# Two-layer network: state-space scan with routed experts, then attention with experts

A Trainium2 kernel in raw Bass, and a series of changes to it. Each change is traced through the code, then its result is given.

`build` records instructions on five lanes: `pe`, `act`, `dve`, `pool` and `sp`. `Lane.do` appends an instruction that adds 1 to the lane's semaphore and returns a mark, and each mark handed to a later call becomes a `wait_ge` on the lane that needs it, unless that lane has already waited for as high a count. `stage1` takes 2048 tokens in four chunks of 512: `prolog` normalises, projects, convolves and gates a chunk with SiLU written through tanh, a loop of 128 steps runs the scans, and `epilog`, `gates` and `ffn` finish the chunk as generators, pulled between the steps except for the last chunk, which runs after the loop. `stage3` projects and convolves queries and keys, passes them through DRAM scratch into `KS` and `QZ`, and runs attention and a second expert layer. PSUM banks are handed on through marks such as `b7` and `f6`, and `meet` makes every lane wait for all the others.

## The inputs

The reference program's inputs, by name, type and shape:

~~~text
L0_attn_x: float32 [1, 2048, 128]
L0_attn_in_proj_w: float32 [128, 512]
L0_attn_conv_w: float32 [256, 1, 4]
L0_attn_conv_b: float32 [256]
L0_attn_x_proj_w: float32 [256, 33]
L0_attn_dt_w: float32 [1, 256]
L0_attn_dt_b: float32 [256]
L0_attn_A_log: float32 [256, 16]
L0_attn_D_param: float32 [256]
L0_attn_out_proj_w: float32 [256, 128]
L0_ffn_shared_w1: float32 [512, 128]
L0_ffn_shared_w2: float32 [128, 512]
L0_ffn_experts_w1: float32 [8, 512, 128]
L0_ffn_experts_w2: float32 [8, 128, 512]
L0_ffn_gate_w: float32 [8, 128]
L1_attn_Wq_w: float32 [128, 128]
L1_attn_Wq_b: float32 [128]
L1_attn_Wk_w: float32 [128, 128]
L1_attn_Wk_b: float32 [128]
L1_attn_Wv_w: float32 [128, 128]
L1_attn_Wv_b: float32 [128]
L1_attn_convq_w: float32 [128, 128, 3]
L1_attn_convq_b: float32 [128]
L1_attn_convk_w: float32 [128, 128, 3]
L1_attn_convk_b: float32 [128]
L1_attn_qproj_w: float32 [128, 256]
L1_attn_qproj_b: float32 [128]
L1_attn_kproj_w: float32 [128, 256]
L1_attn_kproj_b: float32 [128]
L1_attn_tau1_w: float32 [256, 1, 3]
L1_attn_tau1_b: float32 [256]
L1_attn_tau2_w: float32 [16, 256, 1]
L1_attn_tau2_b: float32 [16]
L1_attn_del1_w: float32 [256, 1, 3]
L1_attn_del1_b: float32 [256]
L1_attn_del2_w: float32 [16, 256, 1]
L1_attn_del2_b: float32 [16]
L1_attn_out_w: float32 [128, 128]
L1_attn_out_b: float32 [128]
L1_ffn_W1: float32 [8, 128, 512]
L1_ffn_b1: float32 [8, 512]
L1_ffn_W2: float32 [8, 512, 128]
L1_ffn_b2: float32 [8, 128]
~~~

## The kernel

This version passes the check below. Parts that the changes do not touch are left out, as marked.

~~~python
from contextlib import ExitStack
import concourse.bass as bass
import numpy as np
from concourse import mybir
ALU = mybir.AluOpType
ACT = mybir.ActivationFunctionType
AX = mybir.AxisListType
F32 = mybir.dt.float32
BF16 = mybir.dt.bfloat16
T = 2048
NB = T // 128
NE = 8
NH = 16
TQ = 1024
E20 = float(np.float32(np.exp(20.0)))
LEAD = 0.002037716592261226
PAIRS = [(2.303017180067723, 0.5212684734404347), (1.7051292196135144, 1.388852113778505),
         (0.7105420929209361, 1.7893626000831488), (-0.34221934465336235, 1.5852768471090855),
         (-1.0774327183153332, 0.8401208583996678)]
class Lane:
    def __init__(self, name, sem):
        self.name, self.sem, self.count, self.seen, self.items = name, sem, 0, {}, []
    def wait(self, *marks):
        for m in marks:
            if m is None:
                continue
            if isinstance(m, list):
                self.wait(*m)
                continue
            sem, value = m
            if self.seen.get(sem.name, 0) < value:
                self.seen[sem.name] = value
                self.items.append(lambda e, s=sem, v=value: e.wait_ge(s, v))
    def do(self, fn, *marks):
        self.wait(*marks)
        self.count += 1
        self.items.append(lambda e, s=self.sem: fn(e).then_inc(s, 1))
        return (self.sem, self.count)
    def quiet(self, fn, *marks):
        self.wait(*marks)
        self.items.append(lambda e: fn(e))
    def play(self, e):
        for item in self.items:
            item(e)
def iter_chain(*gens):
    for g in gens:
        yield from g
class Loads:
    def __init__(self, sem):
        self.sem, self.count = sem, 0
    def start(self, lane, out, in_, *marks):
        lane.wait(*marks)
        self.count += 16
        lane.items.append(lambda e: e.dma_start(out, in_).then_inc(self.sem, 16))
    def mark(self):
        return (self.sem, self.count)
def build(nc, A, out):
    with ExitStack() as ctx:
        def sem(name):
            return ctx.enter_context(nc.semaphore(name))
# ... lines 61 to 63 left out
        def sb(name, shape, dt=F32, stack=ctx):
            return stack.enter_context(nc.sbuf_tensor(name, shape, dt))
        def loads(name):
            return Loads(sem(name))
        def scratch(name, shape, dt):
            return nc.dram_tensor(name, shape, dt, kind="Internal").ap()
        PS = ctx.enter_context(nc.psum_tensor("PS", [128, 8, 512], F32))
        def bank(i, n=1):
            return PS[:, i, :] if n == 1 else PS[:, i:i + n, :].rearrange("p a b -> p (a b)")
        def meet():
            marks = [(x.sem, x.count) for x in lanes if x.count]
            for x in lanes:
                x.wait(*marks)
        x_tok = sb("x_tok", [128, NB, 128])
        xnT = sb("xnT", [128, T + 2])
        XN = xnT[:, 1:T + 1]
        ident = sb("ident", [128, 128])
        identb = sb("identb", [128, 128], BF16)
        cst = sb("cst", [128, 5])
        st6 = sb("st6", [128, NB, 6])
        mv = sb("mv", [128, NB, 2])
        rstd = sb("rstd", [128, NB])
        mhalf = sb("mhalf", [128, NB])
        d_x = loads("d_x")
        d_a = loads("d_a")
        d_f = loads("d_f")
        xv = A["L0_attn_x"].rearrange("o (b p) d -> p (o b) d", p=128)
        d_x.start(sp, x_tok[:, :, :], xv)
        c0 = pool.do(lambda e: e.memset(ident[:, :], 0.0))
        c1 = pool.do(lambda e: e.affine_select(out=ident[:, :], in_=ident[:, :], compare_op=ALU.not_equal, fill=1.0,
                                               base=0, pattern=[[-1, 128]], channel_multiplier=1), c0)
        for i, (re_, _) in enumerate(PAIRS):
            c5 = pool.do(lambda e, i=i, re_=re_: e.memset(cst[:, i:i + 1], -re_))
        c2 = pool.do(lambda e: e.memset(mhalf[:, :], -0.5))
        c3 = dve.do(lambda e: e.memset(xnT[:, 0:1], 0.0))
        c4 = dve.do(lambda e: e.memset(xnT[:, T + 1:T + 2], 0.0))
        c_const = [c1, c2, c3, c4]
        def mm(o, l, r, start, stop, *marks, sig=False):
            f = pe.do if sig else pe.quiet
            return f(lambda e: e.matmul(o, l, r, start=start, stop=stop), *marks)
        W = {nm: sb("w_" + nm + "1", [128, 128]) for nm in ("Wq", "Wk", "Wv", "out")}
        W.update({nm: sb("w_" + nm, [128, 3, 128]) for nm in ("convq", "convk")})
        W.update({nm: sb("w_" + nm, [128, 2, 128]) for nm in ("qproj", "kproj")})
        cols = sb("cols", [128, 8])
# ... lines 108 to 125 left out
        def stage1(ph):
            def sa(name, shape, dt=F32):
                return sb(name, shape, dt, ph)
# ... lines 129 to 143 left out
            C = 512
            NA, NR, NW, NP = 6, 3, 5, 4
# ... lines 146 to 155 left out
            U = [sa(f"U{i}", [128, 2, C]) for i in range(3)]
            ZS = [sa(f"ZS{i}", [128, 2, C]) for i in range(2)]
            DL = [sa(f"DL{i}", [128, 2, C]) for i in range(2)]
            DU = [sa(f"DU{i}", [128, 2, C]) for i in range(2)]
# ... lines 160 to 166 left out
            TH = [sa(f"TH{i}", [128, C])[:, :] for i in range(4)]
            HB = [sa(f"HB{i}", [128, C])[:, :] for i in range(8)]
# ... lines 169 to 173 left out
            G = sa("G", [128, 4, 8])
# ... lines 175 to 186 left out
            d_f.start(sp, f_w1[:, 1:9, :], A["L0_ffn_experts_w1"].rearrange("e d h -> d e h"))
            d_f.start(sp, f_w2[:, 0, :, :], A["L0_ffn_shared_w2"].rearrange("(k p) d -> p k d", p=128))
            for x in range(8):
                d_f.start(sp, f_w2[:, 1 + x, :, :], A["L0_ffn_experts_w2"][x].rearrange("(k p) d -> p k d", p=128))
            wa, wf = d_a.mark(), d_f.mark()
            load_weights()
            for w in (w_cv[:, :, :].rearrange("p g k -> p (g k)"), w_cb[:, :]):
                mw = dve.do(lambda e, w=w: e.tensor_scalar(w, w, 0.5, None, ALU.mult), wa)
            z0 = dve.do(lambda e: e.memset(xin[:, :, 0:3], 0.0))
            mA = act.do(lambda e: e.activation(Am[:, :], w_al[:, :, :].rearrange("p g n -> p (g n)"), ACT.Exp), wa)
            mA = act.do(lambda e: e.mul(Am[:, :], Am[:, :], -1.0), mA)
            b7 = [None]
            P = {}
            def norm(tc, xn, st, mark, bk, bfree_, free_xn):
                b0 = 4 * tc
                for b in range(4):
                    m = dve.do(lambda e, b=b: e.bn_stats(st6[:, st + b, :], x_tok[:, b0 + b, :]), mark)
                yield
                for b in range(4):
                    m2 = dve.do(lambda e, b=b: e.bn_aggr(mv[:, st + b, :], st6[:, st + b, :]), m)
                m = dve.do(lambda e: e.tensor_scalar(rstd[:, st:st + 4], mv[:, st:st + 4, 1], 1e-5, None, ALU.add), m2)
                m = pool.do(lambda e: e.tensor_tensor(rstd[:, st:st + 4], rstd[:, st:st + 4], mhalf[:, 0:4], ALU.pow),
                            m, c2)
                yield
                yield
                for b in range(4):
                    n = dve.do(lambda e, b=b: e.tensor_scalar(xn[:, b, :], x_tok[:, b0 + b, :],
                                                              mv[:, st + b, 0:1], rstd[:, st + b:st + b + 1],
                                                              ALU.subtract, ALU.mult), m, free_xn)
                yield
                for b in range(4):
                    t = pe.do(lambda e, b=b: e.transpose(bank(bk)[:, b * 128:(b + 1) * 128], xn[:, b, :],
                                                         ident[:, :]), n, bfree_[0], c1)
                m = act.do(lambda e: e.activation(XN[:, 512 * tc:512 * tc + 512], bank(bk), ACT.Copy), t)
                bfree_[0] = m
                yield
                return m, t
            pm = dict(s16=None, cv=None, xin=None, row=None, vv=None, yy=None, pp=None, sr=None, xn=None)
            def prolog(tc):
# ... lines 226 to 228 left out
                if tc:
                    for g in range(2):
                        z = dve.do(lambda e, g=g: e.tensor_copy(xin[:, g, 0:3], xin[:, g, C:C + 3]), pm["cv"])
                else:
                    z = z0
                mc = []
                for g in range(2):
                    t = mm(bank(7), w_in[:, 128 * g:128 * g + 128], XN[:, ts], True, True, wa, ln, b7[0], sig=True)
                    b7[0] = act.do(lambda e, g=g: e.activation(xin[:, g, 3:3 + C], bank(7), ACT.Copy), t, pm["cv"], z)
                    yield
                    m = dve.do(lambda e, g=g: e.tensor_scalar(cv[:, g, :], xin[:, g, 0:C], w_cv[:, g, 0:1],
                                                              w_cb[:, g:g + 1], ALU.mult, ALU.add),
                               b7[0], z, mw, pm["silu"] if tc else None, pm["pp"])
                    for j in range(1, 4):
                        yield
                        m = dve.do(lambda e, g=g, j=j: e.scalar_tensor_tensor(
                            out=cv[:, g, :], in0=xin[:, g, j:j + C], scalar=w_cv[:, g, j:j + 1], in1=cv[:, g, :],
                            op0=ALU.mult, op1=ALU.add), m)
                    mc.append(m)
                pm["cv"] = m
                yield
                mu = []
                for g in range(2):
                    m = act.do(lambda e, g=g: e.activation(Ux[:, g, :], cv[:, g, :], ACT.Tanh), mc[g],
                               P.get(("u", tc - 3)))
                    yield
                    mu.append(dve.do(lambda e, g=g: e.scalar_tensor_tensor(
                        out=Ux[:, g, :], in0=Ux[:, g, :], scalar=1.0, in1=cv[:, g, :], op0=ALU.add, op1=ALU.mult), m))
                pm["silu"] = mu[-1]
                for g in range(2):
                    t = mm(bank(7), w_in[:, 256 + 128 * g:384 + 128 * g], XN[:, ts], True, True, b7[0], sig=True)
                    m = act.do(lambda e, g=g: e.activation(Zx[:, g, :], bank(7), ACT.Tanh, scale=0.5), t,
                               P.get(("z", tc - 2)))
                    yield
                    b7[0] = dve.do(lambda e, g=g: e.scalar_tensor_tensor(
                        out=Zx[:, g, :], in0=Zx[:, g, :], scalar=1.0, in1=bank(7), op0=ALU.add, op1=ALU.mult), m)
                P["in", tc] = t
                P["mz", tc] = b7[0]
                yield
                for g in range(2):
                    t = mm(bank(7)[0:33, :], w_xp[:, g, :], Ux[:, g, :], g == 0, g == 1, mu[g], b7[0], sig=(g == 1))
                mr = act.do(lambda e: e.activation(row[0:33, :], bank(7)[0:33, :], ACT.Copy), t, pm["row"])
                b7[0] = mr
                yield
                sp3 = [Sx[32 * k:32 * k + 32, :] for k in range(3)]
# ... lines 274 to 283 left out
                for g in range(2):
                    t = mm(bank(7), w_dt[32:33, 128 * g:128 * g + 128], row[32:33, :], True, True, mr, b7[0], sig=True)
                    v1 = act.do(lambda e, g=g: e.activation(vv[:, :], bank(7), ACT.Identity, bias=w_db[:, g:g + 1]),
                                t, pm["vv"])
                    v2 = act.do(lambda e, g=g: e.activation(yy, bank(7), ACT.Abs, bias=w_db[:, g:g + 1]), t,
                                pm["yy"], mu)
                    b7[0] = v2
                    v2 = act.do(lambda e: e.activation(yy, yy, ACT.Exp, scale=-1.0), v2)
                    yield
                    m = dve.do(lambda e: e.tensor_scalar(pp_, yy, LEAD, None, ALU.mult), v2, pm["pp"], mu)
                    for i, (_, im) in enumerate(PAIRS):
                        mq = act.do(lambda e, i=i: e.activation(sq[i % 2], yy, ACT.Square, bias=cst[:, i:i + 1]), v2,
                                    fsq[i % 2], pm["xn"], c5)
                        yield
                        m = fsq[i % 2] = dve.do(lambda e, i=i, im=im: e.scalar_tensor_tensor(
                            out=pp_, in0=sq[i % 2], scalar=im * im, in1=pp_, op0=ALU.add, op1=ALU.mult), m, mq)
                        yield
                    pm["yy"] = m
                    m = dve.do(lambda e, g=g: e.scalar_tensor_tensor(out=Dx[:, g, :], in0=vv[:, :], scalar=0.0,
                                                                     in1=pp_, op0=ALU.max, op1=ALU.add), m, v1,
                               P.get(("dlr", tc - 2)))
                    pm["vv"] = pm["pp"] = m
                    P["dl", tc].append(m)
                    P["du", tc].append(pool.do(lambda e, g=g: e.tensor_tensor(Vx[:, g, :], Dx[:, g, :], Ux[:, g, :],
                                                                              ALU.mult), m, mu[g],
                                               P.get(("dur", tc - 2))))
                    yield
                pm["row"] = [t, m3]
                pm["xn"] = [pm["xn"], fsq[1]]
            def spread_row(dst, k, rhs, marks, row_):
                t = mm(bank(2 + k), sel[:, row_, :], rhs, True, True, bc23[k], c_sel, *marks, sig=True)
                return t
            bc23 = [None, None]
            fa, fr_, fw, fp, fB, fC = [None] * NA, [None] * NR, [None] * NW, [None] * NP, [None] * 3, [None] * 3
            NS = 128
            Mx = {}
            hm = {}
            yev = [None, None]
            def at_(k):
                tc, r = divmod(k, 32)
                return tc, r // 2, r % 2
# ... lines 325 to 350 left out
            def scanP(k):
                a, r, p = ab[k % NA], rb[k % NR], pb[k % NP]
                Mx["p", k] = dve.do(lambda e: e.tensor_tensor_scan(out=p, data0=a, data1=r, initial=0.0, op0=ALU.mult,
                                                                   op1=ALU.max), Mx["a", k], Mx["r", k], fp[k % NP])
                fr_[k % NR] = Mx["p", k]
            def mulW(k):
                w, p = wb[k % NW], pb[k % NP]
                Mx["w", k] = dve.do(lambda e: e.scalar_tensor_tensor(out=w, in0=p, scalar=1.0, in1=w, op0=ALU.min,
                                                                     op1=ALU.mult), Mx["p", k], Mx["w", k])
# ... lines 360 to 368 left out
            def partD(k):
                tc, n, g = at_(k)
                i = (k // 2) % 3
                w, p = wb[k % NW], pb[k % NP]
                c = 16 * g + n
                m = pool.do(lambda e: e.tensor_tensor(w, p, Cb[i], ALU.mult), Mx["x", k], Mx["C", k])
                fC[i] = m
                fp[k % NP] = m
                if tc < 3:
                    hm[c] = pool.do(lambda e: e.tensor_copy(hl[:, c:c + 1], p[:, C - 1:C]), Mx["x", k])
                    fp[k % NP] = hm[c]
                Mx["c", k] = m
            def partE(k):
                tc, n, g = at_(k)
                t = mm(bank(g), ident[:, :], wb[k % NW], n == 0, n == 15, Mx["c", k], yev[g], sig=True)
                fw[k % NW] = t
                late.append((k, t))
            late = []
            def collect():
                while late:
                    k, t = late.pop(0)
                    tc, n, g = at_(k)
                    if n < 15:
                        continue
                    Ux = U[tc % 3]
                    m = dve.do(lambda e: e.scalar_tensor_tensor(out=Ux[:, g, :], in0=Ux[:, g, :],
                                                                scalar=w_D[:, g:g + 1], in1=bank(g),
                                                                op0=ALU.mult, op1=ALU.add), t, P["du", tc][g])
                    yev[g] = m
                    P["y", tc, g] = m
            def epilog(tc):
                Ux, Zx = U[tc % 3], ZS[tc % 2]
                for g in range(2):
                    m = dve.do(lambda e, g=g: e.scalar_tensor_tensor(out=Ux[:, g, :], in0=Ux[:, g, :], scalar=0.5,
                                                                     in1=Zx[:, g, :], op0=ALU.mult, op1=ALU.mult),
                               P["y", tc, g], P["mz", tc])
                P["z", tc] = m
                yield
                for j in range(4):
                    tb = slice(128 * j, 128 * j + 128)
                    for g in range(2):
                        t = mm(bank(6)[:, 128 * j:128 * j + 128], Ux[:, g, tb], w_out[:, g, :], g == 0, g == 1,
                               m, f6[0], sig=True)
                P["u", tc] = t
                yield
                yield
                yield
                xs = x_tok[:, 4 * tc:4 * tc + 4, :].rearrange("p b d -> p (b d)")
                m = dve.do(lambda e: e.tensor_tensor(xs, xs, bank(6), ALU.add), t)
                f6[0] = m
                yield
                ln, em["xn"] = yield from norm(tc, xn2, 8 + 4 * (tc % 2), [m, P["in", tc]], 6, f6, em["xn"])
                em["ln"] = ln
                for b in range(4):
                    t = mm(bank(6)[:, 8 * b:8 * b + 8], XN[:, 512 * tc + 128 * b:512 * tc + 128 * b + 128], f_g[:, :],
                           True, True, wf, ln, sig=True)
                yield
                f6[0] = dve.do(lambda e: e.tensor_copy(lg[:, :, :].rearrange("p b x -> p (b x)"), bank(6)[:, 0:32]), t)
                yield
            def gates(tc):
                m = f6[0]
                def bc(v):
                    return v.unsqueeze(2).to_broadcast([128, 4, 8])
                def first_max(src, mv_, onehot, m):
                    m = dve.do(lambda e: e.tensor_reduce(mv_, src, AX.X, ALU.max), m)
                    m = dve.do(lambda e: e.tensor_tensor(tmp[:, :, :], src, bc(mv_), ALU.is_equal), m)
                    yield
                    m = dve.do(lambda e: e.tensor_tensor(tmp[:, :, :], tmp[:, :, :], rank[:, :, :], ALU.mult), m, rk)
                    m = dve.do(lambda e: e.tensor_reduce(mx[:, 2, :], tmp[:, :, :], AX.X, ALU.max), m)
                    yield
                    return dve.do(lambda e: e.tensor_tensor(onehot, tmp[:, :, :], bc(mx[:, 2, :]), ALU.is_equal), m)
                m = yield from first_max(lg[:, :, :], mx[:, 0, :], oh[:, :, :], m)
                m = dve.do(lambda e: e.scalar_tensor_tensor(out=lg[:, :, :], in0=oh[:, :, :], scalar=-3.0e38,
                                                            in1=lg[:, :, :], op0=ALU.mult, op1=ALU.add), m)
                m = yield from first_max(lg[:, :, :], mx[:, 1, :], G[:, :, :], [m, em["G"]] if em["G"] else m)
                m = dve.do(lambda e: e.tensor_tensor(mx[:, 2, :], mx[:, 1, :], mx[:, 0, :], ALU.subtract), m)
                yield
                m = act.do(lambda e: e.activation(mx[:, 2, :], mx[:, 2, :], ACT.Exp), m)
                yield
                m = dve.do(lambda e: e.tensor_scalar(mx[:, 3, :], mx[:, 2, :], 2.0, 2.0, ALU.mult, ALU.add), m)
                m = dve.do(lambda e: e.reciprocal(mx[:, 3, :], mx[:, 3, :]), m)
                m = dve.do(lambda e: e.tensor_tensor(mx[:, 2, :], mx[:, 2, :], mx[:, 3, :], ALU.mult), m)
                yield
                m = dve.do(lambda e: e.tensor_tensor(oh[:, :, :], oh[:, :, :], bc(mx[:, 3, :]), ALU.mult), m)
                m = dve.do(lambda e: e.tensor_tensor(G[:, :, :], G[:, :, :], bc(mx[:, 2, :]), ALU.mult), m)
                m = dve.do(lambda e: e.tensor_tensor(G[:, :, :], G[:, :, :], oh[:, :, :], ALU.add), m)
                yield
                em["gate"] = m
                yield
            def both(a, b):
                while next(a, 0) is None:
                    yield
                    next(b)
                    yield
                yield from b
# ... lines 464 to 467 left out
            def ffn(tc):
                ts = slice(512 * tc, 512 * tc + 512)
                i = 36 * tc
                for e_ in range(9):
                    for j in range(4):
                        k, tk, hk = i % 2, i % 4, i % 8
                        t = mm(bank(4 + k), f_w1[:, e_, 128 * j:128 * j + 128], XN[:, ts], True, True, fu[k], wf,
                               em["ln"], sig=True)
                        m = act.do(lambda e, k=k, tk=tk: e.activation(TH[tk], bank(4 + k), ACT.Tanh, scale=0.5), t,
                                   ft[tk])
                        pend.append((hk, e_, j, tk, k, m))
                        i += 1
                        if len(pend) > 1:
                            hide()
                        if e_:
                            down(tc, (0, 2, 1, 1)[j])
                        yield
                hide()
                for n in (0, 2, 1, 1, 0):
                    down(tc, n)
                    yield
                em["G"] = P["x", tc] = f6[0]
# ... lines 490 to 518 left out
            xm = [None] * 4
            def drain(gen):
                for _ in gen:
                    pass
            def pull(gen):
                if gen is not None:
                    next(gen, None)
            def SCH(r):
                return 3 if 3 <= r < 10 else 1 + r % 2
            first = prolog(0)
            next(first)
            next(first)
            s0 = pool.do(lambda e: e.memset(sel[:, :, :], 0.0))
            for k in range(3):
                s0 = pool.do(lambda e, k=k: e.affine_select(
# ... lines 534 to 543 left out
            sgen = None
            pgen = None
            owed = 0
            for k in range(-3, NS + 2):
                if k >= 0 and k % 32 == 0 and k // 32 < 3:
                    pgen = prolog(k // 32 + 1)
                if k % 32 == 3 and k > 32:
                    if sgen is not None:
                        drain(sgen)
                    tc = k // 32 - 1
                    sgen = iter_chain(epilog(tc), both(gates(tc), ffn(tc)))
                if k + 3 < NS:
                    partA(k + 3)
                if 0 <= k < NS:
                    mulW(k)
                pull(pgen)
                n = SCH(k % 32)
                if 0 <= k + 2 < NS:
# ... lines 562 to 564 left out
                if 0 <= k + 1 < NS:
                    scanP(k + 1)
                pull(sgen)
                if 0 <= k < NS:
                    scanX(k)
                pull(pgen)
                if 0 <= k - 1 < NS:
                    partD(k - 1)
                if n > 2:
                    pull(sgen)
                collect()
                if 0 <= k - 2 < NS:
                    partE(k - 2)
                if k % 32 == 27 and pgen is not None:
                    drain(pgen)
                    pgen = None
            if sgen is not None:
                drain(sgen)
            def later():
                for tc in range(3):
                    _, pm["xn"] = yield from norm(tc, xn1, 4 * (tc % 2), P["x", tc], 7, b7, pm["xn"])
            collect()
            lgen = later()
            for _ in iter_chain(epilog(3), both(gates(3), ffn(3))):
                pull(lgen)
            drain(lgen)
            meet()
        def stage3(ph):
            def sa(name, shape, dt=F32):
                return sb(name, shape, dt, ph)
            ww = d_w.mark()
            tauR = sa("tauR", [128, T])
            va = sa("va", [128, NB, NH, 32])
            QZ = sa("QZ", [128, 2, NH, 512], BF16)
            tmpl = sa("tmpl", [128, NH])
            KS = sa("KS", [128, 8, T], BF16)
# ... lines 601 to 622 left out
            TC = [aa[:, 2048 * i:2048 * i + 2048] for i in range(4)]
            PD = [aa[:, 8192 + 2056 * i:8192 + 2056 * i + T + 2] for i in range(2)]
# ... lines 625 to 658 left out
            zq = pool.do(lambda e: e.memset(va[:, :, :, :], 0.0))
            zq = pool.do(lambda e: e.memset(va[:, :, :, 8:9], 1.0), zq)
            zb = [act.do(lambda e: e.activation(QZ[:, 0, :, :], tmpl[:, :].unsqueeze(2).to_broadcast([128, NH, 512]),
                                                ACT.Copy), z1)]
            free = [None] * 8
            order = (("Wk", "convk", "kproj", 1), ("Wq", "convq", "qproj", 0))
            ev_, ev2 = {}, {}
            bk = 0
            for wn, cn, pn, i in order:
                for q in range(4):
                    k = 2 + bk % 4
                    bk += 1
                    t = mm(bank(k), W[wn][:, :], XN[:, 512 * q:512 * q + 512], True, True, free[k], ww, ln[q], sig=True)
                    free[k] = ev_[i, q] = act.do(lambda e, k=k, q=q, i=i: e.activation(
                        PD[i][:, 1 + 512 * q:513 + 512 * q], bank(k), ACT.Identity, bias=cols[:, i:i + 1]), t, ww)
            mcv = {}
            for i in range(2):
                for g in range(2):
                    c = TC[2 * i + g]
                    m = dve.do(lambda e, i=i, g=g, c=c: e.tensor_scalar(
                        c, xnT[:, 0:T], t1w[:, i, g, 0:1], t1w[:, i, g, 3:4], ALU.mult, ALU.add), ww, ln[3], mxn)
                    for j in (1, 2):
                        m = dve.do(lambda e, i=i, g=g, j=j, c=c: e.scalar_tensor_tensor(
                            out=c, in0=xnT[:, j:j + T], scalar=t1w[:, i, g, j:j + 1], in1=c,
                            op0=ALU.mult, op1=ALU.add), m)
                    mcv[i, g] = m
            ev3, lastp = {}, {}
            def conv(wn, cn, pn, i):
                nonlocal bk
                for q in range(4):
                    k = 2 + bk % 4
                    bk += 1
                    for j in range(3):
                        t = mm(bank(k), W[cn][:, j, :], PD[i][:, 512 * q + j:512 * q + j + 512], j == 0, j == 2,
                               free[k], ev_[i, q], ev_[i, min(q + 1, 3)], zp[-1], sig=(j == 2))
                    free[k] = ev2[i, q] = act.do(lambda e, k=k, q=q, i=i: e.activation(
                        C3[i][:, 512 * q:512 * q + 512], bank(k), ACT.Identity, bias=cols[:, 2 + i:3 + i]), t, mxn)
            def proj(wn, cn, pn, i):
                nonlocal bk
                for q in range(4):
                    k = 2 + bk % 4
                    bk += 1
                    mm(bank(k), W[pn][:, 0, :], PD[i][:, 1 + 512 * q:513 + 512 * q], True, False, free[k])
                    t = mm(bank(k), W[pn][:, 1, :], C3[i][:, 512 * q:512 * q + 512], False, True, ev2[i, q], sig=True)
                    free[k] = ev3[i, q] = act.do(lambda e, k=k, q=q, i=i: e.activation(
                        C3[i][:, 512 * q:512 * q + 512], bank(k), ACT.Identity, bias=cols[:, 4 + i:5 + i]), t)
            gl, ms = {}, {}
            def gelu(i):
                for g in range(2):
                    gl[i, g] = act.do(lambda e, c=TC[2 * i + g]: e.activation(c, c, ACT.Gelu), mcv[i, g])
            def gate(i, before):
                nonlocal bk
                for q in range(4):
                    s = slice(512 * q, 512 * q + 512)
                    k = 2 + bk % 4
                    bk += 1
                    w2, o, bcol, M = ((t2w, tauR, cols[:, 6:7], 128), (d2w, delT, cols[0:16, 7:8], 16))[i]
# ... lines 716 to 721 left out
            def parts_of(src, outs, *marks):
                m = dve.do(lambda e: e.tensor_copy(outs[0], src), *marks)
                m = dve.do(lambda e: e.tensor_tensor(src, src, outs[0], ALU.subtract), m)
                m = dve.do(lambda e: e.tensor_copy(outs[1], src), m)
                m = dve.do(lambda e: e.tensor_tensor(src, src, outs[1], ALU.subtract), m)
                return dve.do(lambda e: e.tensor_copy(outs[2], src), m)
# ... lines 728 to 731 left out
            def load_q(qc):
                sl = qc % 2
                qs = slice(512 * qc, 512 * qc + 512)
                for hh in range(2):
                    for gi, pk in enumerate(grp[0]):
                        srcd = sc[pk, :, qs].rearrange("(a b r) t -> b r a t", b=2, r=8)[hh]
                        d_q[sl].start(sp, QZ[64 * hh + 8 * gi:64 * hh + 8 * gi + 8, sl, hh:NH:2, :], srcd, mqs[qc], zb[sl],
                                      used[sl])
                    if qc >= 2:
                        d_q[sl].start(sp, QZ[64 * hh + 51:64 * hh + 54, sl, hh:NH:2, :], zrow[:, :].unsqueeze(1).to_broadcast([3, 8, 512]), zz, used[sl])
                qkm[qc] = d_q[sl].mark()
            conv(*order[0])
            gelu(0)
            proj(*order[0])
            gelu(1)
            mk = parts_of(C3[1], kp, ev3[1, 3])
            for k in range(3):
                d_sk.start(sp, sc[3 + k, :, :], kp[k], mk)
            mks = d_sk.mark()
            for hh in range(2):
                for gi, pk in enumerate(grp[1]):
                    srcd = sc[3 + pk].rearrange("(a b r) t -> b r a t", b=2, r=8)[hh]
                    d_r.start(sp, KS[64 * hh + 8 * gi:64 * hh + 8 * gi + 8, :, :], srcd, mks, z2)
            ttc = gate(0, None)
            ttd = gate(1, ttc)
            md = parts_of(delT, dpart, ms[1, 3], ttc)
            for k in range(3):
                d_sd.start(sp, sc[6, 16 * k:16 * k + 16, :], dpart[k], md)
            mds = d_sd.mark()
            for hh in range(2):
                for k in range(3):
                    srcd = sc[6, 16 * k:16 * k + 16, :].rearrange("(a b) t -> b a t", b=2)[hh:hh + 1, :, :]
                    d_r.start(sp, KS[64 * hh + 48 + k:64 * hh + 49 + k, :, :], srcd, mds, z2)
            mqk = d_r.mark()
            conv(*order[1])
            proj(*order[1])
            tq = (pe.sem, pe.count)
            for q in range(4):
                s = slice(512 * q, 512 * q + 512)
                m = dve.do(lambda e, s=s: e.scalar_tensor_tensor(
                    out=C3[0][:, s], in0=C3[0][:, s], scalar=float(8.0 ** -0.5), in1=tauR[:, s], op0=ALU.mult,
                    op1=ALU.mult), ms[0, q], ev3[0, q])
                m = parts_of(C3[0][:, s], [qp[:, k, s] for k in range(3)], m, ttd)
                for k in range(3):
                    d_sq[q].start(sp, sc[k, :, s], qp[:, k, s], m)
                mqs.append(d_sq[q].mark())
                if q == 0:
                    load_q(0)
            zb.append(act.do(lambda e: e.activation(QZ[:, 1, :, :], tmpl[:, :].unsqueeze(2).to_broadcast(
                [128, NH, 512]), ACT.Copy), z1, mks, mds))
            for q in range(4):
                k = 2 + q
                for b in range(4):
                    tb = 4 * q + b
                    t = mm(bank(k)[:, 128 * b:128 * b + 128], XN[:, 128 * tb:128 * tb + 128], W["Wv"][:, :],
                           True, True, free[k], sig=True)
                for b in range(4):
                    tb = 4 * q + b
# ... lines 790 to 794 left out
            NG = 16
# ... lines 796 to 817 left out
            hw2 = ([aa[:, 14336 + 512 * x:14848 + 512 * x] for x in range(4)]
                   + [tauR[:, 512 * x:512 * x + 512] for x in range(4)])
            stt = dict(xn4=None, gT=None, n3=mqs + [tq], mxh=None, nm=tq, at=tq, att=tq, oe=mqs, last=None)
            d_n = loads("d_n")
            d_m = loads("d_m")
            mrow = {}
            def first_maxima():
                buf = [aa[:, 512 * i:512 * i + 512] for i in range(8)]
                fb, fk = [fP[0]] * 8, [ln[3], None] + free[2:6]
                cnt = 0
                for b in range(4):
                    for h in range(4):
                        m = None
                        for c in range(4):
                            k, i = cnt % 6, (cnt // 2) % 8
                            cnt += 1
                            t = mm(bank(k), QZ[:, 0, h, 128 * b:128 * b + 128], KS[:, h // 2, 512 * c:512 * c + 512],
                                   True, True, fk[k], mqk, qkm[0], sig=True)
                            if c % 2 == 0:
                                fk[k] = ma = act.do(lambda e, k=k, i=i: e.activation(buf[i], bank(k), ACT.Copy), t,
                                                    fb[i])
                            else:
                                init = buf[(i - 1) % 8][:, 511:512] if c == 3 else -3.0e38
                                fk[k] = m = dve.do(lambda e, k=k, i=i, init=init: e.tensor_tensor_scan(
                                    out=buf[i], data0=bank(k), data1=buf[i], initial=init, op0=ALU.max, op1=ALU.max),
                                    t, ma, m)
                        m = dve.do(lambda e, b=b, h=h, i=i: e.tensor_scalar(mxh[:, b, h:h + 1], buf[i][:, 511:512],
                                                                           -1.0, None, ALU.mult), m)
                        fb[i] = fb[(i - 1) % 8] = m
                fS[:] = fk[0:3]
                fM[:] = fk[3:6]
                fP[:] = [m] * 3
                yield from finish_maxima(0, m)
# ... lines 851 to 934 left out
            def prepare(q, ok, m):
# ... lines 936 to 959 left out
                def count(dst, src, n, m):
                    m = dve.do(lambda e: e.tensor_tensor(c16[:, :, 0:n], src.unsqueeze(2).to_broadcast([128, 4, n]),
                                                         kk[:, :, 0:n], ALU.is_ge), m, cm)
                    return dve.do(lambda e: e.tensor_reduce(dst, c16[:, :, 0:n], AX.X, ALU.add), m)
# ... lines 964 to 995 left out
                yield
            def pull(gen, n=1):
                for _ in range(n):
                    if gen is not None and next(gen, 0) == 0:
                        return None
                return gen
            def drain(gen):
                for _ in gen:
                    pass
            def all_maxima():
                for G in range(NG):
                    if G % 4 == 2 and G < 14:
                        load_q(G // 4 + 1)
                    yield from maxima(G) if G else first_maxima()
            d_o = loads("d_o")
            ov = out.rearrange("o (b p) d -> p (o b) d", p=128)
            HB = [free0[:, 512 * x:512 * x + 512] for x in range(8)]
            ub = [3]
            fu = [None] * 4
            def experts():
# ... lines 1016 to 1039 left out
                for i, (q, e_, j) in enumerate(units):
# ... lines 1041 to 1051 left out
                    yield
                while blocks:
                    block()
                yield
            gen = all_maxima()
            xg = None
            gen = pull(gen, 3 + 26)
            post = None
            for G in range(NG):
                qc, hg = divmod(G, 4)
                if 1 <= G <= 8:
                    d_g.start(sp, hw1[G - 1], A["L1_ffn_W1"][G - 1])
                    d_g.start(sp, hw2[G - 1].rearrange("p (k d) -> p k d", k=4),
# ... lines 1065 to 1102 left out
            while post is not None or xg is not None:
                post = pull(post)
                xg = pull(xg)
            sp.wait(d_o.mark())
        for n, stage in ((2, stage1), (4, stage3)):
            with ExitStack() as ph:
# ... lines 1109 to 1113 left out
def play(ctx, nc, lanes):
    pe, act, dve, pool, sp = lanes
    block = ctx.enter_context(nc.Block())
    @block.tensor
    def _(e):
        pe.play(e)
    @block.scalar
    def _(e):
        act.play(e)
    @block.vector
    def _(e):
        dve.play(e)
    @block.gpsimd
    def _(e):
        pool.play(e)
    @block.sync
    def _(e):
        sp.play(e)
def finish(ctx, nc, lanes, x_tok, out, loads, meet):
    d_o = loads("d_o")
    meet()
    d_o.start(lanes[4], out.rearrange("o (b p) d -> p (o b) d", p=128), x_tok[:, :, :])
    lanes[4].wait(d_o.mark())
    play(ctx, nc, lanes)
DEBUG = 0
def kernel(**inputs):
    import numpy as _np
    import concourse.bacc as _bacc
    from concourse import mybir as _mybir
    from concourse.bass_utils import run_bass_kernel_spmd as _run
    a = {k: _np.asarray(v) for k, v in inputs.items()}
    lay = dict(a)
    for n in ("L0_attn_conv_b", "L0_attn_dt_b", "L0_attn_D_param"):
        lay[n] = a[n].reshape(2, 128).T
    lay["L0_ffn_shared_w1"] = a["L0_ffn_shared_w1"].T
    lay["L0_ffn_shared_w2"] = a["L0_ffn_shared_w2"].T
    lay["L0_ffn_experts_w1"] = a["L0_ffn_experts_w1"].transpose(0, 2, 1)
    lay["L0_ffn_experts_w2"] = a["L0_ffn_experts_w2"].transpose(0, 2, 1)
    lay["L0_ffn_gate_w"] = a["L0_ffn_gate_w"].T
    for n in ("Wq_w", "Wk_w", "Wv_w", "out_w", "qproj_w", "kproj_w"):
        lay["L1_attn_" + n] = a["L1_attn_" + n].T
    for n in ("convq_w", "convk_w"):
        lay["L1_attn_" + n] = a["L1_attn_" + n].transpose(1, 2, 0)
    rep = _np.repeat(a["L1_attn_tau2_b"], 8)
    lay["cols"] = _np.stack([lay.pop("L1_attn_" + n) for n in ("Wq_b", "Wk_b", "convq_b", "convk_b", "qproj_b",
                                                              "kproj_b")]
                            + [rep, _np.pad(lay.pop("L1_attn_del2_b"), (0, 112))], axis=1)
    lay.pop("L1_attn_tau2_b")
    lay["t1w"] = _np.stack([_np.concatenate([lay.pop(f"L1_attn_{n}_w").reshape(128, 2, 3),
                                             lay.pop(f"L1_attn_{n}_b").reshape(128, 2, 1)], axis=2)
                            for n in ("tau1", "del1")], axis=1)
    lay["L1_attn_tau2_w"] = _np.repeat(a["L1_attn_tau2_w"][:, :, 0], 8, axis=0).T
    lay["L1_attn_del2_w"] = a["L1_attn_del2_w"][:, :, 0].T
    lay["L1_ffn_b1"] = a["L1_ffn_b1"].reshape(8, 4, 128).transpose(2, 0, 1)
    nc = _bacc.Bacc("TRN2", target_bir_lowering=False, num_devices=1)
    arrays, aps = {}, {}
    for n, v in lay.items():
        v = _np.ascontiguousarray(v)
        arrays[f"in_{n}"] = v
        aps[n] = nc.dram_tensor(f"in_{n}", v.shape, _mybir.dt.from_np(v.dtype), kind="ExternalInput").ap()
    o = nc.dram_tensor("out_0", (1, 2048, 128), _mybir.dt.float32, kind="ExternalOutput").ap()
    build(nc, aps, o)
    r = _run(nc, [arrays], core_ids=[0])
    return r.results[0]["out_0"]
~~~

## The check

Each version is built for the chip and then run in the instruction-level simulator with its race detector on. The run must end, and the outputs must be finite and agree with the reference within bounds. A version can fail by a data race (a PSUM bank conflict among them), a semaphore race, a deadlock, NaN or inf, wrong values, a read of memory that it has not written, or a refusal by the build. The simulator fills memory that was never written with NaN and refuses most reads of bytes that still belong to an earlier tile.

## Change 1, to the kernel above

~~~diff
--- before.py
+++ after.py
@@ -411,8 +411,6 @@
                                m, f6[0], sig=True)
                 P["u", tc] = t
                 yield
-                yield
-                yield
                 xs = x_tok[:, 4 * tc:4 * tc + 4, :].rearrange("p b d -> p (b d)")
                 m = dve.do(lambda e: e.tensor_tensor(xs, xs, bank(6), ALU.add), t)
                 f6[0] = m
@@ -524,7 +522,7 @@
                 if gen is not None:
                     next(gen, None)
             def SCH(r):
-                return 3 if 3 <= r < 10 else 1 + r % 2
+                return 3 if 2 <= r < 8 else 1 + r % 2
             first = prolog(0)
             next(first)
             next(first)
~~~

The change removes two yields from `epilog` after the `w_out` matmuls and moves the window in which `SCH` returns 3 to steps 2 through 7. Two things are to be checked: whether the addition into `xs` stays ordered after the matmuls that fill `bank(6)`, and whether every mark in `P` that `sgen` and `prolog` read is recorded by the time they are pulled.

Eight matmuls, four `j` by two `g`, fill `bank(6)`, and `t` keeps the mark of the last. The addition into `xs` is issued with that `t`. By the Trainium skill's page "TensorE: Matmul & The Clock Gate", matmuls complete in program order, so this count means all eight have ended. Removing a yield moves the place where the addition, and what follows it in the generator, is appended to the lanes. Each wait names a mark already returned by an append, so the append order itself closes no circle.

The last step of chunk `tc` is 32·tc + 31. `partE` takes it at remainder 1 of the next chunk, and `collect` records `P["y", tc, 1]` at remainder 2. `epilog(tc)` is created at remainder 3; the added pulls at remainder 2 reach only the older generator or `None`. For chunk 3 the `collect()` after the loop comes before `epilog(3)`. For chunks 1 to 3 `P["mz", tc]` and `P["in", tc]` are recorded by the drain at remainder 27; `prolog(0)` starts before the loop, and the change does not touch it.

The first pull of `epilog` records `P["z", tc]`. `prolog` has had seven printed pulls by then, while eleven printed yields precede its read. `P["u", 0]` comes from a generator started at step 35, and `prolog(3)` starts at step 64.

Verdict: it passes the check.

Result: the version passed the check.

## Change 2, to the kernel above

~~~diff
--- before.py
+++ after.py
@@ -238,7 +238,7 @@
                     yield
                     m = dve.do(lambda e, g=g: e.tensor_scalar(cv[:, g, :], xin[:, g, 0:C], w_cv[:, g, 0:1],
                                                               w_cb[:, g:g + 1], ALU.mult, ALU.add),
-                               b7[0], z, mw, pm["silu"] if tc else None, pm["pp"])
+                               b7[0], z, pm["silu"] if tc else None, pm["pp"])
                     for j in range(1, 4):
                         yield
                         m = dve.do(lambda e, g=g, j=j: e.scalar_tensor_tensor(
@@ -249,19 +249,14 @@
                 yield
                 mu = []
                 for g in range(2):
-                    m = act.do(lambda e, g=g: e.activation(Ux[:, g, :], cv[:, g, :], ACT.Tanh), mc[g],
-                               P.get(("u", tc - 3)))
-                    yield
-                    mu.append(dve.do(lambda e, g=g: e.scalar_tensor_tensor(
-                        out=Ux[:, g, :], in0=Ux[:, g, :], scalar=1.0, in1=cv[:, g, :], op0=ALU.add, op1=ALU.mult), m))
+                    mu.append(act.do(lambda e, g=g: e.activation(Ux[:, g, :], cv[:, g, :], ACT.Silu), mc[g],
+                                     P.get(("u", tc - 3))))
                 pm["silu"] = mu[-1]
+                mz = []
                 for g in range(2):
                     t = mm(bank(7), w_in[:, 256 + 128 * g:384 + 128 * g], XN[:, ts], True, True, b7[0], sig=True)
-                    m = act.do(lambda e, g=g: e.activation(Zx[:, g, :], bank(7), ACT.Tanh, scale=0.5), t,
-                               P.get(("z", tc - 2)))
-                    yield
-                    b7[0] = dve.do(lambda e, g=g: e.scalar_tensor_tensor(
-                        out=Zx[:, g, :], in0=Zx[:, g, :], scalar=1.0, in1=bank(7), op0=ALU.add, op1=ALU.mult), m)
+                    b7[0] = act.do(lambda e, g=g: e.activation(Zx[:, g, :], bank(7), ACT.Silu), t,
+                                   P.get(("z", tc - 2)))
                 P["in", tc] = t
                 P["mz", tc] = b7[0]
                 yield
~~~

The change replaces the tanh-based gating of `Ux` and `Zx` in `prolog` with single `ACT.Silu` activations and drops the wait on `mw` before the convolution. Two things are to be checked: whether `cv`, formed from `w_cv` and `w_cb`, reaches `ACT.Silu` at the scale that function expects, and whether the factor 0.5 in `epilog` matches the scale of `Zx`.

The loop that ends in `mw` multiplies `w_cv` and `w_cb` by 0.5 and is untouched. `z0` follows it on the same lane with a higher count, so the wait on `z` still puts the halving first and dropping `mw` costs no order. `cv` therefore holds x/2. The tanh form gave (tanh(x/2) + 1) · x/2 = x·sigmoid(x) from that half. `ACT.Silu` gives (x/2)·sigmoid(x/2): 0.731 instead of 1.762 at x = 2. This wrong `Ux` enters the `w_xp` matmuls, `Vx` and the `w_D` term.

`Zx` was (tanh(z/2) + 1) · z, which is 2·z·sigmoid(z), and `epilog` removes that 2 with `scalar=0.5`. Now `ACT.Silu` of `bank(7)` writes z·sigmoid(z), while `epilog` still multiplies by 0.5, so the gated product is halved once more. This is a second fault; the first is met earlier, since `prolog` writes `Ux` before `epilog` runs on the chunk.

Both errors pass through `w_out` into `x_tok`, the residual that all later layers read, so `out` is wrong.

Verdict: it gives wrong values.

Result: the version gave wrong values.

~~~text
output 0 (1, 2048, 128): relative error 9.700e-01 (under 2e-2 is asked for); farthest at (0, 1421, 27): -3.5884547233581543 for 5.536898136138916
~~~

## Change 3, on top of change 1

~~~diff
--- before.py
+++ after.py
@@ -399,8 +399,7 @@
             def epilog(tc):
                 Ux, Zx = U[tc % 3], ZS[tc % 2]
                 for g in range(2):
-                    m = dve.do(lambda e, g=g: e.scalar_tensor_tensor(out=Ux[:, g, :], in0=Ux[:, g, :], scalar=0.5,
-                                                                     in1=Zx[:, g, :], op0=ALU.mult, op1=ALU.mult),
+                    m = dve.do(lambda e, g=g: e.tensor_tensor(Ux[:, g, :], Ux[:, g, :], Zx[:, g, :], ALU.mult),
                                P["y", tc, g], P["mz", tc])
                 P["z", tc] = m
                 yield
@@ -522,7 +521,7 @@
                 if gen is not None:
                     next(gen, None)
             def SCH(r):
-                return 3 if 2 <= r < 8 else 1 + r % 2
+                return 3 if 3 <= r < 10 else 1 + r % 2
             first = prolog(0)
             next(first)
             next(first)
~~~

The change replaces the `scalar_tensor_tensor` in `epilog`, which multiplied by 0.5, with a plain product of `Ux` and `Zx`, and returns the `SCH` window to steps 3 through 9. Two things are to be checked: whether `Zx` as `prolog` writes it has the scale that the plain product needs, and whether every mark that `sgen` reads is recorded before its pull.

`prolog` writes `Zx` in two instructions that the diff leaves alone. ScalarE stores tanh(z/2) through `ACT.Tanh, scale=0.5`, and the Vector engine then forms (tanh(z/2) + 1) · z from `scalar=1.0, in1=bank(7)`. Since tanh(z/2) + 1 equals 2·sigmoid(z), `Zx` holds 2·z·sigmoid(z): 3.523 at z = 2, where the SiLU gate is 1.762. `Ux` carries no inverse factor, because `w_cv` and `w_cb` are halved at `mw` and (tanh(x/2) + 1) · x/2 is already x·sigmoid(x). In the version it starts from, `scalar=0.5` took out the 2. The plain product keeps it.

The marks are in order. `partE` takes the chunk's last step at remainder 1, `collect` records `P["y", tc, 1]` at remainder 2, and the generator is created at `k % 32 == 3`. For chunk 3 the `collect()` after the loop comes before `epilog(3)`. For chunks 1 to 3 `P["mz", tc]` is recorded by the drain at remainder 27; `prolog(0)` starts before the loop, and the change does not touch it.

The `w_out` matmuls are linear, so `bank(6)` receives twice the branch, and the addition into `xs` stores a wrong residual that the norm, the router and every later layer read.

Verdict: it gives wrong values.

Result: the version gave wrong values.

~~~text
output 0 (1, 2048, 128): relative error 9.179e-01 (under 2e-2 is asked for); farthest at (0, 487, 61): 8.166040420532227 for -1.0673959255218506
~~~
